# Start-up order of the sync engine's DMA queue in the attention phase: batch-0 key copies, x loads and raw weight loads

A Trainium2 kernel in raw Bass, reviewed for correctness before it was run.

## The reference

~~~python
import numpy as np
import jax
import jax.numpy as jnp
def _softmax(x, axis=-1):
    return jax.nn.softmax(x, axis=axis)
def _gelu(x):
    return jax.nn.gelu(x, approximate=True)
def _silu(x):
    return jax.nn.silu(x)
def _sigmoid(x):
    return jax.nn.sigmoid(x)
def _layernorm(x, axis=-1, eps=1e-05):
    m = jnp.mean(x, axis=axis, keepdims=True)
    v = jnp.var(x, axis=axis, keepdims=True)
    return (x - m) / jnp.sqrt(v + eps)
def _scatter_add(tgt, idx, src, axis=0):
    return tgt.at[idx].add(src)
def _segment_sum(src, seg, n):
    return jax.ops.segment_sum(src, seg, n)
kernel_name = 'mk_seq_postln_d1_jaxref_r4_8599d7'
def setup_inputs(seed: int=0):
    np.random.seed(seed)
    _w = jnp.asarray
    def _L0_attn_setup():
        import jax, jax.numpy as jnp
        import numpy as np
        import math
        E = 256
        H = 64
        B = 4
        S = 512
        key = jax.random.key(seed)
        ks = jax.random.split(key, 9)
        x = jax.random.normal(ks[0], (B, S, E), dtype=jnp.float32)
        def he(k, fan_in, shape):
            return jax.random.normal(k, shape, dtype=jnp.float32) * jnp.sqrt(2.0 / fan_in)
        wq = he(ks[1], E, (E, H))
        bq = jnp.zeros((H,), jnp.float32)
        wk = he(ks[2], E, (E, H))
        bk = jnp.zeros((H,), jnp.float32)
        wv = he(ks[3], E, (E, H))
        bv = jnp.zeros((H,), jnp.float32)
        wo = he(ks[4], H, (H, E))
        bo = jnp.zeros((E,), jnp.float32)
        return {'x': x, 'wq': wq, 'bq': bq, 'wk': wk, 'bk': bk, 'wv': wv, 'bv': bv, 'wo': wo, 'bo': bo}
    _L0_attn_in = _L0_attn_setup()
    def _L0_ffn_setup():
        import jax, jax.numpy as jnp
        import numpy as np
        DIM = 256
        DEPTH = 2
        HEADS = 8
        DIM_HEAD = 64
        WINDOW = 128
        INNER = HEADS * DIM_HEAD
        HID = int(DIM * 4 * 2 / 3)
        B, N = (2, 2048)
        QK_SCALE = 8.0
        def shift_token(t):
            t1, t2 = jnp.split(t, 2, axis=-1)
            t2 = jnp.pad(t2, ((0, 0), (1, 0), (0, 0)))[:, :-1]
            return jnp.concatenate([t1, t2], axis=-1)
        def l2norm(t):
            return t / jnp.clip(jnp.linalg.norm(t, axis=-1, keepdims=True), 1e-12)
        def rotate_half(x):
            x1, x2 = jnp.split(x, 2, axis=-1)
            return jnp.concatenate([-x2, x1], axis=-1)
        def rotary_xpos(q, k):
            n = q.shape[-2]
            half_idx = jnp.arange(0, DIM_HEAD, 2, dtype=jnp.float32)
            inv_freq = 1.0 / 10000.0 ** (half_idx / DIM_HEAD)
            t = jnp.arange(n, dtype=jnp.float32)
            freqs = t[:, None] * inv_freq[None, :]
            freqs = jnp.concatenate([freqs, freqs], axis=-1)
            base = (half_idx + 0.4 * DIM_HEAD) / (1.4 * DIM_HEAD)
            power = (t - n // 2) / float(WINDOW // 2)
            scale = base[None, :] ** power[:, None]
            scale = jnp.concatenate([scale, scale], axis=-1)
            cos, sin = (jnp.cos(freqs), jnp.sin(freqs))
            q = q * cos * scale + rotate_half(q) * sin * scale
            k = k * cos / scale + rotate_half(k) * sin / scale
            return (q, k)
        def local_attention(q, k, v):
            b, h, n, d = q.shape
            w = n // WINDOW
            bq = q.reshape(b, h, w, WINDOW, d) * QK_SCALE
            bk = k.reshape(b, h, w, WINDOW, d)
            bv = v.reshape(b, h, w, WINDOW, d)
            def look_around(t):
                p = jnp.pad(t, ((0, 0), (0, 0), (1, 0), (0, 0), (0, 0)))
                return jnp.concatenate([p[:, :, :w], p[:, :, 1:]], axis=3)
            bk, bv = (look_around(bk), look_around(bv))
            bt = jnp.arange(n).reshape(w, WINDOW)
            btp = jnp.pad(bt, ((1, 0), (0, 0)), constant_values=-1)
            btk = jnp.concatenate([btp[:w], btp[1:]], axis=1)
            sim = jnp.einsum('bhwid,bhwjd->bhwij', bq, bk)
            i = bt[:, :, None]
            j = btk[:, None, :]
            mask = (i < j) | (i > j + WINDOW) | (j == -1)
            sim = jnp.where(mask, -jnp.finfo(sim.dtype).max, sim)
            attn = jax.nn.softmax(sim, axis=-1)
            out = jnp.einsum('bhwij,bhwjd->bhwid', attn, bv)
            return out.reshape(b, h, n, d)
        def _layer(x, wqkv, qs, ksc, wo, lg, lb, w1, b1, w2, b2):
            b, n, _ = x.shape
            h = shift_token(x)
            qkv = h @ wqkv
            q, k, v = jnp.split(qkv, 3, axis=-1)
            to_heads = lambda t: t.reshape(b, n, HEADS, DIM_HEAD).transpose(0, 2, 1, 3)
            q, k, v = (to_heads(q), to_heads(k), to_heads(v))
            q = l2norm(q) * qs
            k = l2norm(k) * ksc
            q, k = rotary_xpos(q, k)
            o = local_attention(q, k, v)
            o = o.transpose(0, 2, 1, 3).reshape(b, n, INNER)
            x = x + o @ wo
            h = shift_token(x)
            mu = h.mean(-1, keepdims=True)
            var = h.var(-1, keepdims=True)
            h = (h - mu) / jnp.sqrt(var + 1e-05) * lg + lb
            h = h @ w1 + b1
            a, g = jnp.split(h, 2, axis=-1)
            h = a * jax.nn.gelu(g, approximate=False)
            x = x + h @ w2 + b2
            return x
        key = jax.random.key(seed)
        ks = jax.random.split(key, 6)
        return {'x': jax.random.normal(ks[0], (B, N, DIM), jnp.float32), 'wqkv': jax.random.normal(ks[1], (DEPTH, DIM, 3 * INNER), jnp.float32) * 0.02, 'q_scale': jnp.ones((DEPTH, DIM_HEAD), jnp.float32), 'k_scale': jnp.ones((DEPTH, DIM_HEAD), jnp.float32), 'wo': jax.random.normal(ks[2], (DEPTH, INNER, DIM), jnp.float32) * 0.02, 'ln_g': jnp.ones((DEPTH, DIM), jnp.float32), 'ln_b': jnp.zeros((DEPTH, DIM), jnp.float32), 'w1': jax.random.normal(ks[3], (DEPTH, DIM, 2 * HID), jnp.float32) * 0.02, 'b1': jnp.zeros((DEPTH, 2 * HID), jnp.float32), 'w2': jax.random.normal(ks[4], (DEPTH, HID, DIM), jnp.float32) * 0.02, 'b2': jnp.zeros((DEPTH, DIM), jnp.float32)}
    _L0_ffn_in = _L0_ffn_setup()
    _d = {'L0_attn_x': _L0_attn_in['x'], 'L0_attn_wq': _L0_attn_in['wq'], 'L0_attn_bq': _L0_attn_in['bq'], 'L0_attn_wk': _L0_attn_in['wk'], 'L0_attn_bk': _L0_attn_in['bk'], 'L0_attn_wv': _L0_attn_in['wv'], 'L0_attn_bv': _L0_attn_in['bv'], 'L0_attn_wo': _L0_attn_in['wo'], 'L0_attn_bo': _L0_attn_in['bo'], 'L0_ffn_wqkv': _L0_ffn_in['wqkv'], 'L0_ffn_q_scale': _L0_ffn_in['q_scale'], 'L0_ffn_k_scale': _L0_ffn_in['k_scale'], 'L0_ffn_wo': _L0_ffn_in['wo'], 'L0_ffn_ln_g': _L0_ffn_in['ln_g'], 'L0_ffn_ln_b': _L0_ffn_in['ln_b'], 'L0_ffn_w1': _L0_ffn_in['w1'], 'L0_ffn_b1': _L0_ffn_in['b1'], 'L0_ffn_w2': _L0_ffn_in['w2'], 'L0_ffn_b2': _L0_ffn_in['b2']}
    _x0 = _d['L0_attn_x']
    _d['L0_attn_x'] = jax.random.normal(jax.random.fold_in(jax.random.key(seed), 1), (8, 1024, 256), dtype=_x0.dtype)
    del _x0
    return _d
def reference(L0_attn_x, L0_attn_wq, L0_attn_bq, L0_attn_wk, L0_attn_bk, L0_attn_wv, L0_attn_bv, L0_attn_wo, L0_attn_bo, L0_ffn_wqkv, L0_ffn_q_scale, L0_ffn_k_scale, L0_ffn_wo, L0_ffn_ln_g, L0_ffn_ln_b, L0_ffn_w1, L0_ffn_b1, L0_ffn_w2, L0_ffn_b2):
    def _L0_attn_ref(x, wq, bq, wk, bk, wv, bv, wo, bo):
        import jax, jax.numpy as jnp
        import numpy as np
        import math
        E = 256
        H = 64
        B = 4
        S = 512
        q = x @ wq + bq
        k = x @ wk + bk
        v = x @ wv + bv
        scale = 1.0 / math.sqrt(H)
        w = jnp.einsum('bqh,bkh->bqk', q, k) * scale
        seq = x.shape[1]
        mask = jnp.triu(jnp.ones((1, seq, seq), dtype=w.dtype), 1) * -100000000000.0
        w = w + mask
        w = jax.nn.softmax(w, axis=-1)
        z = jnp.einsum('bqk,bkh->bqh', w, v)
        z = z @ wo + bo
        return z
    def _L0_ffn_ref(x, wqkv, q_scale, k_scale, wo, ln_g, ln_b, w1, b1, w2, b2):
        import jax, jax.numpy as jnp
        import numpy as np
        DIM = 256
        DEPTH = 2
        HEADS = 8
        DIM_HEAD = 64
        WINDOW = 128
        INNER = HEADS * DIM_HEAD
        HID = int(DIM * 4 * 2 / 3)
        B, N = (2, 2048)
        QK_SCALE = 8.0
        def shift_token(t):
            t1, t2 = jnp.split(t, 2, axis=-1)
            t2 = jnp.pad(t2, ((0, 0), (1, 0), (0, 0)))[:, :-1]
            return jnp.concatenate([t1, t2], axis=-1)
        def l2norm(t):
            return t / jnp.clip(jnp.linalg.norm(t, axis=-1, keepdims=True), 1e-12)
        def rotate_half(x):
            x1, x2 = jnp.split(x, 2, axis=-1)
            return jnp.concatenate([-x2, x1], axis=-1)
        def rotary_xpos(q, k):
            n = q.shape[-2]
            half_idx = jnp.arange(0, DIM_HEAD, 2, dtype=jnp.float32)
            inv_freq = 1.0 / 10000.0 ** (half_idx / DIM_HEAD)
            t = jnp.arange(n, dtype=jnp.float32)
            freqs = t[:, None] * inv_freq[None, :]
            freqs = jnp.concatenate([freqs, freqs], axis=-1)
            base = (half_idx + 0.4 * DIM_HEAD) / (1.4 * DIM_HEAD)
            power = (t - n // 2) / float(WINDOW // 2)
            scale = base[None, :] ** power[:, None]
            scale = jnp.concatenate([scale, scale], axis=-1)
            cos, sin = (jnp.cos(freqs), jnp.sin(freqs))
            q = q * cos * scale + rotate_half(q) * sin * scale
            k = k * cos / scale + rotate_half(k) * sin / scale
            return (q, k)
        def local_attention(q, k, v):
            b, h, n, d = q.shape
            w = n // WINDOW
            bq = q.reshape(b, h, w, WINDOW, d) * QK_SCALE
            bk = k.reshape(b, h, w, WINDOW, d)
            bv = v.reshape(b, h, w, WINDOW, d)
            def look_around(t):
                p = jnp.pad(t, ((0, 0), (0, 0), (1, 0), (0, 0), (0, 0)))
                return jnp.concatenate([p[:, :, :w], p[:, :, 1:]], axis=3)
            bk, bv = (look_around(bk), look_around(bv))
            bt = jnp.arange(n).reshape(w, WINDOW)
            btp = jnp.pad(bt, ((1, 0), (0, 0)), constant_values=-1)
            btk = jnp.concatenate([btp[:w], btp[1:]], axis=1)
            sim = jnp.einsum('bhwid,bhwjd->bhwij', bq, bk)
            i = bt[:, :, None]
            j = btk[:, None, :]
            mask = (i < j) | (i > j + WINDOW) | (j == -1)
            sim = jnp.where(mask, -jnp.finfo(sim.dtype).max, sim)
            attn = jax.nn.softmax(sim, axis=-1)
            out = jnp.einsum('bhwij,bhwjd->bhwid', attn, bv)
            return out.reshape(b, h, n, d)
        def _layer(x, wqkv, qs, ksc, wo, lg, lb, w1, b1, w2, b2):
            b, n, _ = x.shape
            h = shift_token(x)
            qkv = h @ wqkv
            q, k, v = jnp.split(qkv, 3, axis=-1)
            to_heads = lambda t: t.reshape(b, n, HEADS, DIM_HEAD).transpose(0, 2, 1, 3)
            q, k, v = (to_heads(q), to_heads(k), to_heads(v))
            q = l2norm(q) * qs
            k = l2norm(k) * ksc
            q, k = rotary_xpos(q, k)
            o = local_attention(q, k, v)
            o = o.transpose(0, 2, 1, 3).reshape(b, n, INNER)
            x = x + o @ wo
            h = shift_token(x)
            mu = h.mean(-1, keepdims=True)
            var = h.var(-1, keepdims=True)
            h = (h - mu) / jnp.sqrt(var + 1e-05) * lg + lb
            h = h @ w1 + b1
            a, g = jnp.split(h, 2, axis=-1)
            h = a * jax.nn.gelu(g, approximate=False)
            x = x + h @ w2 + b2
            return x
        for l in range(DEPTH):
            x = _layer(x, wqkv[l], q_scale[l], k_scale[l], wo[l], ln_g[l], ln_b[l], w1[l], b1[l], w2[l], b2[l])
        return x
    x = L0_attn_x
    x = _layernorm(x + _L0_attn_ref(x, L0_attn_wq, L0_attn_bq, L0_attn_wk, L0_attn_bk, L0_attn_wv, L0_attn_bv, L0_attn_wo, L0_attn_bo), axis=-1)
    x = _layernorm(x + _L0_ffn_ref(x, L0_ffn_wqkv, L0_ffn_q_scale, L0_ffn_k_scale, L0_ffn_wo, L0_ffn_ln_g, L0_ffn_ln_b, L0_ffn_w1, L0_ffn_b1, L0_ffn_w2, L0_ffn_b2), axis=-1)
    return x
_drawn_inputs = setup_inputs
def setup_inputs(seed=0):
    import zlib
    import numpy as np
    out = dict(_drawn_inputs(seed))
    spreads = {'L0_attn_bq': (0.0, 0.1),
     'L0_attn_bk': (0.0, 0.8),
     'L0_attn_bv': (0.0, 0.1),
     'L0_attn_bo': (0.0, 0.1),
     'L0_ffn_q_scale': (1.0, 0.6),
     'L0_ffn_k_scale': (1.0, 0.6),
     'L0_ffn_ln_g': (1.0, 0.6),
     'L0_ffn_ln_b': (0.0, 0.8),
     'L0_ffn_b1': (0.0, 0.8),
     'L0_ffn_b2': (0.0, 0.1)}
    factors = {}
    for name, (base, spread) in spreads.items():
        noise = np.random.default_rng([zlib.crc32(name.encode()), seed]).standard_normal(out[name].shape)
        drawn = base * np.exp(spread * noise) if base else spread * noise
        out[name] = jnp.asarray(drawn.astype(out[name].dtype))
    for name, factor in factors.items():
        out[name] = (out[name] * factor).astype(out[name].dtype)
    return out
~~~

## The kernel before

This version passed the check below.

Parts that the change does not touch are left out, as marked.

~~~python
from contextlib import ExitStack
import concourse.bass as bass
from concourse import mybir
ALU = mybir.AluOpType
ACT = mybir.ActivationFunctionType
AX = mybir.AxisListType
F32 = mybir.dt.float32
F32R = mybir.dt.float32r
P = 128
B = 8
S = 1024
NW = S // P
E = 256
KE = E // P
D = 64
H = 8
INNER = H * D
DEPTH = 2
HID = E * 4 * 2 // 3
HF = HID // P
HR = HID - HF * P
W1C = 2 * HF + 1
GR = 64
EPS = 1e-5
NORM_FLOOR = 1e-24
BIG = 3e38
MASK1 = 1e11
MASK2 = 1e24
O_QKV, O_WO = 0, KE * 3 * INNER
O_W1 = O_WO + (INNER // P) * E
O_W2 = O_W1 + KE * W1C * P
NWC = O_W2 + (HF + 1) * E
WCH = DEPTH * NWC // B
WPART = WCH // 4
QKV_PARTS = 8
TABW = NW * 4 * D
ROWS = S + 1
PB1 = W1C
NPAR = E + 2 * KE + PB1
def post_norm_block(nc, x, wqk, wv, wo0, bqk, bvo, w_all, b2, par, tab_base, tab_scale, masks, cmask, eye, zrow, out):
    x_d = nc.dram_tensor("x_rows", [(DEPTH * B) * ROWS, E], F32).ap()
    mid_d = nc.dram_tensor("mid_rows", [B * ROWS, P], F32).ap()
    wh_d = nc.dram_tensor("w_high", [P, DEPTH * NWC], F32).ap()
    wl_d = nc.dram_tensor("w_low", [P, DEPTH * NWC], F32).ap()
    tab_d = nc.dram_tensor("rope_tables", [P, TABW], F32).ap()
    with ExitStack() as ctx:
        def sb(name, shape, dt=F32):
            return ctx.enter_context(nc.sbuf_tensor(name, shape, dt))
        shared = dict(
            ident=sb("ident", [P, P]), mask=sb("mask", [P, 2, 2 * P]), b2_s=sb("b2_rows", [P, DEPTH, E]),
            par_s=sb("columns", [P, DEPTH, 2 * KE + W1C]), rope=sb("rope_tab", [P, NW, 4, D]),
            wq_h=sb("wqkv_h", [P, O_WO], F32R), wq_l=sb("wqkv_l", [P, O_WO], F32R))
        attention_phase(nc, x, wqk, wv, wo0, bqk, bvo, w_all, b2, par, tab_base, tab_scale, masks, cmask, eye, zrow,
                        x_d, mid_d, wh_d, wl_d, tab_d, shared)
        layers_phase(nc, x_d, mid_d, wh_d, wl_d, tab_d, out, shared)
def need(engine, semaphore, value):
    if not isinstance(value, int) or value > 0:
        engine.wait_ge(semaphore, value)
def three_pass(pe, out, lhs, rhs, start, stop):
    (lh, ll), (rh, rl) = lhs, rhs
    pe.matmul(out, lh, rh, start=start, stop=False)
    pe.matmul(out, lh, rl, start=False, stop=False)
    return pe.matmul(out, ll, rh, start=False, stop=stop)
def attention_phase(nc, x, wqk, wv, wo0, bqk, bvo, w_all, b2, par, tab_base, tab_scale, masks, cmask, eye, zrow,
                    x_d, mid_d, wh_d, wl_d, tab_d, shared):
    with ExitStack() as ctx:
        def sb(name, shape, dt=F32):
            return ctx.enter_context(nc.sbuf_tensor(name, shape, dt))
        def ps(name, shape):
            return ctx.enter_context(nc.psum_tensor(name, shape, F32))
        def sem(name):
            return ctx.enter_context(nc.semaphore(name))
        x_nat = sb("a_x", [P, 2, NW, E])
        x_bo = sb("a_x_plus_bo", [P, 4, E])
        xT = sb("a_xT", [P, KE, S])
        q_hl = sb("a_q_high_low", [P, 2, S], F32R)
        k_h, k_l = sb("a_k_high_twice", [P, 2, S], F32R), sb("a_k_low_twice", [P, 2, S], F32R)
        v = sb("a_v", [P, 2, NW, D])
        prob = sb("a_prob", [P, 4, S])
        pT = sb("a_pT", [P, 2, NW, P])
        zT = sb("a_zT", [P, 2, P])
        y = sb("a_y", [P, 4, E])
        x1 = sb("a_x1", [P, 2, E])
        raw = sb("a_wraw", [P, WCH])
        raw_h, raw_l = sb("a_wraw_h", [P, WCH], F32R), sb("a_wraw_l", [P, WCH], F32R)
        wqk_s, wv_s, wo_s = sb("a_wqk", [P, KE, P]), sb("a_wv", [P, KE, D]), sb("a_wo_twice", [P, E])
        bqk_s = sb("a_bqk", [P, 1])
        bvo_s = sb("a_bvo", [P, D + E])
        cm = sb("a_cmask", [P, S])
        ident, rope = shared["ident"], shared["rope"]
        tab = sb("a_tab", [P, NW, 4 * D])
        tsc = sb("a_tsc", [P, DEPTH, 4 * D])
        tab1 = sb("a_tab_layer1", [P, NW, 4 * D])
        low = sb("a_low", [P, NW])
        rsum, rinv = sb("a_rsum", [P, NW]), sb("a_rinv", [P, NW])
        stats = sb("a_stats", [P, NW, 6])
        mv = sb("a_mv", [P, NW, 2])
        ve, rstd = sb("a_var_eps", [P, NW]), sb("a_rstd", [P, NW])
        half = sb("a_half", [P, 2])
        score = [ps("a_scoreA", [P, S]), ps("a_scoreB", [P, S])]
        turn = [ps("a_turn0", [P, 512]), ps("a_turn1", [P, 512])]
        pz = ps("a_pz", [P, 512])
        py = ps("a_py", [P, 512])
        x_in = [[sem(f"a_x_in{n}_{m}") for m in range(2)] for n in range(NW // 2)]
        ident_in, w_in, consts_in, tab_in = (sem(f"a_{n}_in") for n in ("ident", "w", "consts", "tab"))
        raw_in = [sem(f"a_raw_in{n}") for n in range(4)]
        shared_in, qkv_in = sem("a_shared_in"), sem("a_wqkv_in")
        x1_out = [sem("a_x1_out0"), sem("a_x1_out1")]
        w_out = [sem(f"a_w_out{n}") for n in range(4)]
        tab_out, zero_out = sem("a_tab_out"), sem("a_zero_out")
        s_half, s_tab, s_wq, s_bq = sem("a_half_set"), sem("a_tab_done"), sem("a_wq_scaled"), sem("a_bq_scaled")
        s_rawh, s_rawl = sem("a_raw_h_done"), sem("a_raw_l_done")
        p_xT, xT_done = sem("a_x_turned"), sem("a_xT_done")
        p_qk, qh_done, ql_done = sem("a_qk_product"), sem("a_q_h_done"), sem("a_q_l_done")
        kh_done, kl_done = sem("a_k_h_done"), sem("a_k_l_done")
        kh_twice, kl_twice = [sem("a_k_h_twice0"), sem("a_k_h_twice1")], [sem("a_k_l_twice0"), sem("a_k_l_twice1")]
        p_v, v_done = sem("a_v_product"), sem("a_v_done")
        p_s, s_low, s_exp = sem("a_score_done"), sem("a_low_done"), sem("a_exp_done")
        p_pT, pT_done = sem("a_p_turned"), sem("a_pT_done")
        p_z, s_rinv, zT_done = sem("a_z_product"), sem("a_rinv_done"), sem("a_zT_done")
        p_y, y_done, xbo_done = sem("a_y_product"), sem("a_y_done"), sem("a_xbo_done")
        s_mv, s_ve, s_rstd, x1_done = sem("a_mv_done"), sem("a_vareps_done"), sem("a_rstd_done"), sem("a_x1_done")
        block = ctx.enter_context(nc.Block())
        pieces_of = [(j + 4) // 4 for j in range(NW)]
        pieces_until = [sum(pieces_of[:j]) for j in range(NW + 1)]
        PIECES = pieces_until[NW]
        LAST = 3
        def all_batches(step):
            for s in range(B + LAST):
                step(lambda lag: s - lag if 0 <= s - lag < B else None)
        def exists(b):
            return b is not None
        @block.sync
        def _(sp):
            def load_x(b, n):
                if exists(b):
                    need(sp, p_xT, 4 * (b - 2) + n + 1)
                    need(sp, xbo_done, NW * (b - 2) + 2 * n + 2)
                    sp.dma_start(x_nat[:, b % 2, 2 * n:2 * n + 2],
                                 x[b * S + 2 * n * P:b * S + (2 * n + 2) * P, :].rearrange("(t p) e -> p t e", p=P))\
                        .then_inc(x_in[n][b % 2], 16)
            def k_high_again(b, n):
                if exists(b):
                    c = slice(n * 512, (n + 1) * 512)
                    sp.wait_ge(kh_done, 2 * b + n + 1)
                    need(sp, p_s, NW * (b - 1))
                    sp.dma_start(k_h[0:D, b % 2, c].bitcast(F32), k_h[D:P, b % 2, c].bitcast(F32)).then_inc(kh_twice[n], 16)
            def k_low_again(b, n):
                if exists(b):
                    c = slice(n * 512, (n + 1) * 512)
                    sp.wait_ge(kl_done, 2 * b + n + 1)
                    sp.dma_start(k_l[0:D, b % 2, c].bitcast(F32), k_l[D:P, b % 2, c].bitcast(F32)).then_inc(kl_twice[n], 16)
            def load_raw(b, n):
                if exists(b):
                    need(sp, s_rawl, 4 * (b - 1) + n + 1)
                    c = slice(n * WPART, (n + 1) * WPART)
                    sp.dma_start(raw[:, c], w_all[:, b * WCH + n * WPART:b * WCH + (n + 1) * WPART]).then_inc(raw_in[n], 16)
            def store_split(b, n):
                if exists(b):
                    at, c = b * WCH + n * WPART, slice(n * WPART, (n + 1) * WPART)
                    sp.wait_ge(s_rawl, 4 * b + n + 1)
                    sp.dma_start(wh_d[:, at:at + WPART], raw_h[:, c].bitcast(F32)).then_inc(w_out[n], 16)
                    sp.dma_start(wl_d[:, at:at + WPART], raw_l[:, c].bitcast(F32)).then_inc(w_out[n], 16)
            def store_x1(b, j):
                if exists(b):
                    sp.wait_ge(x1_done, NW * b + j + 1)
                    row = b * ROWS + 1 + j * P
                    sp.dma_start(x_d[row:row + P, :], x1[:, j % 2]).then_inc(x1_out[j % 2], 16)
            def load_qkv(b, n):
                if b is not None and b >= B - 2:
                    n += 4 * (b - (B - 2))
                    if n == 0:
                        for m in range(4):
                            sp.wait_ge(w_out[m], 32 * (B // 2))
                    c = slice(n * O_WO // QKV_PARTS, (n + 1) * O_WO // QKV_PARTS)
                    sp.dma_start(shared["wq_h"][:, c].bitcast(F32), wh_d[:, c]).then_inc(qkv_in, 16)
                    sp.dma_start(shared["wq_l"][:, c].bitcast(F32), wl_d[:, c]).then_inc(qkv_in, 16)
            sp.dma_start(ident[:], eye).then_inc(ident_in, 16)
            for n in range(NW // 2):
                load_x(0, n)
            sp.dma_start(wqk_s[:], wqk).then_inc(w_in, 16)
            sp.dma_start(bqk_s[:], bqk).then_inc(w_in, 16)
            sp.dma_start(wv_s[:], wv).then_inc(w_in, 16)
            sp.dma_start(bvo_s[:], bvo.partition_broadcast(P)).then_inc(consts_in, 16)
            sp.dma_start(cm[:], cmask).then_inc(consts_in, 16)
            for side in range(2):
                sp.dma_start(wo_s[side * D:(side + 1) * D], wo0).then_inc(consts_in, 16)
            load_x(1, 0)
            load_x(1, 1)
            for n in range(4):
                load_raw(0, n)
            load_x(1, 2)
            load_x(1, 3)
            sp.dma_start(tab[:], tab_base).then_inc(tab_in, 16)
            for layer in range(DEPTH):
                sp.dma_start(tsc[:, layer], tab_scale[layer].partition_broadcast(P)).then_inc(tab_in, 16)
            sp.dma_start(shared["mask"][:], masks).then_inc(shared_in, 16)
            sp.dma_start(shared["par_s"][:], par).then_inc(shared_in, 16)
            for layer in range(DEPTH):
                sp.dma_start(shared["b2_s"][:, layer], b2[layer].partition_broadcast(P)).then_inc(shared_in, 16)
            sp.dma_start(x_d.rearrange("(b r) e -> b r e", r=ROWS)[:, 0, :], zrow).then_inc(zero_out, 16)
            sp.dma_start(mid_d.rearrange("(b r) e -> b r e", r=ROWS)[:, 0, :], zrow[0:B, 0:P]).then_inc(zero_out, 16)
            def step(at):
                if at(1) not in (0, 1):
                    load_x(at(1), 0)
                if at(1) not in (0, 1):
                    load_x(at(1), 1)
                if at(1) not in (0,):
                    load_raw(at(1), 0)
                if at(1) not in (0, 1):
                    load_x(at(1), 2)
                if at(1) not in (0, 1):
                    load_x(at(1), 3)
                store_x1(at(2), 0)
                store_x1(at(2), 1)
                if at(1) not in (0,):
                    load_raw(at(1), 1)
                store_x1(at(2), 2)
                store_x1(at(2), 3)
                k_high_again(at(1), 0)
                if at(1) not in (0,):
                    load_raw(at(1), 2)
                if at(1) not in (0,):
                    load_raw(at(1), 3)
                k_low_again(at(1), 0)
                k_low_again(at(1), 1)
                store_split(at(1), 0)
                load_qkv(at(1), 0)
                k_high_again(at(1), 1)
                store_x1(at(2), 4)
                store_x1(at(2), 5)
                store_x1(at(2), 6)
                store_x1(at(2), 7)
                store_split(at(1), 1)
                load_qkv(at(1), 1)
                store_split(at(1), 2)
                load_qkv(at(1), 2)
                store_split(at(1), 3)
                load_qkv(at(1), 3)
            all_batches(step)
            sp.wait_ge(s_tab, DEPTH * NW)
            sp.dma_start(tab_d, tab1[:]).then_inc(tab_out, 16)
            for j in range(2):
                sp.wait_ge(x1_out[j], 16 * B * NW // 2)
            for n in range(4):
                sp.wait_ge(w_out[n], 32 * B)
            sp.wait_ge(tab_out, 16)
            sp.wait_ge(zero_out, 32)
            sp.wait_ge(shared_in, 16 * (2 + DEPTH))
            sp.wait_ge(qkv_in, 32 * QKV_PARTS)
        @block.gpsimd
        def _(pool):
            pool.memset(half[:], -0.5).then_inc(s_half, 1)
            pool.wait_ge(s_half, 1)
            pool.wait_ge(consts_in, 64)
            def x_plus_bo(b, j):
                if exists(b):
                    if j % 2 == 0:
                        pool.wait_ge(x_in[j // 2][b % 2], 16 * (b // 2 + 1))
                    need(pool, y_done, NW * b + j - 3)
                    pool.tensor_tensor(x_bo[:, j % 4], x_nat[:, b % 2, j], bvo_s[:, D:D + E], ALU.add).then_inc(xbo_done, 1)
            def inverse_std(b, m):
                if exists(b):
                    pool.wait_ge(s_ve, 4 * b + m + 1)
                    pool.tensor_tensor(rstd[:, 2 * m:2 * m + 2], ve[:, 2 * m:2 * m + 2], half[:], ALU.pow).then_inc(s_rstd, 1)
            def raw_low(b, n):
                if exists(b):
                    c = slice(n * WPART, (n + 1) * WPART)
                    pool.wait_ge(s_rawh, 4 * b + n + 1)
                    need(pool, w_out[n], 32 * b)
                    pool.tensor_tensor(raw_l[:, c], raw[:, c], raw_h[:, c].bitcast(F32), ALU.subtract).then_inc(s_rawl, 1)
            def rope_table(b, n):
                if exists(b):
                    layer, window = divmod(2 * b + n, NW)
                    if b == 0 and n == 0:
                        pool.wait_ge(tab_in, 16 * (1 + DEPTH))
                    to = rope[:, window].rearrange("p c d -> p (c d)") if layer == 0 else tab1[:, window]
                    pool.tensor_tensor(to, tab[:, window], tsc[:, layer], ALU.mult).then_inc(s_tab, 1)
            def step(at):
                rope_table(at(2), 1)
                x_plus_bo(at(1), 2)
                inverse_std(at(2), 2)
                x_plus_bo(at(1), 3)
                inverse_std(at(2), 3)
                x_plus_bo(at(1), 4)
                raw_low(at(1), 1)
                raw_low(at(1), 2)
                raw_low(at(1), 3)
                rope_table(at(1), 0)
                x_plus_bo(at(1), 5)
                inverse_std(at(1), 0)
                inverse_std(at(1), 1)
                x_plus_bo(at(1), 6)
                x_plus_bo(at(1), 7)
                x_plus_bo(at(0), 0)
                x_plus_bo(at(0), 1)
                raw_low(at(0), 0)
            all_batches(step)
        @block.scalar
        def _(act):
            def x_out(b, n, bank):
                if exists(b):
                    act.wait_ge(p_xT, 4 * b + n + 1)
                    need(act, p_qk, 2 * (b - 1) + n // 2 + 1)
                    need(act, p_v, 2 * (b - 1) + n // 2 + 1)
                    act.activation(xT[:, :, n * 256:(n + 1) * 256], bank[:].rearrange("p (k t) -> p k t", k=KE),
                                   ACT.Copy).then_inc(xT_done, 1)
            def q_high(b, n, bank):
                if exists(b):
                    if b == 0 and n == 0:
                        act.wait_ge(s_bq, 1)
                    act.wait_ge(p_qk, 2 * b + n + 1)
                    need(act, p_s, NW * (b - 1))
                    act.activation(q_hl[0:D, b % 2, n * 512:(n + 1) * 512], bank[0:D], ACT.Identity,
                                   bias=bqk_s[0:D, 0:1]).then_inc(qh_done, 1)
            def k_high(b, n, bank):
                if exists(b):
                    act.wait_ge(p_qk, 2 * b + n + 1)
                    need(act, p_s, NW * (b - 1))
                    act.activation(k_h[D:P, b % 2, n * 512:(n + 1) * 512], bank[D:P], ACT.Identity,
                                   bias=bqk_s[D:P, 0:1]).then_inc(kh_done, 1)
            def exponential(b, j):
                if exists(b):
                    nk = (j + 1) * P
                    act.wait_ge(s_low, NW * b + j + 1)
                    act.activation(prob[:, j % 4, 0:nk], prob[:, j % 4, 0:nk], ACT.Exp,
                                   bias=low[:, j:j + 1], scale=-1.0, accum_out=rsum[:, j:j + 1]).then_inc(s_exp, 1)
            def probs_out(b, j, n, bank):
                if exists(b):
                    c0, c1 = 4 * n, min(4 * n + 4, j + 1)
                    act.wait_ge(p_pT, PIECES * b + pieces_until[j] + n + 1)
                    need(act, p_z, NW * b + j - 1)
                    act.activation(pT[:, j % 2, c0:c1, :], bank[:, 0:(c1 - c0) * P].rearrange("p (c t) -> p c t", t=P),
                                   ACT.Copy).then_inc(pT_done, 1)
            def raw_high(b, n):
                if exists(b):
                    c = slice(n * WPART, (n + 1) * WPART)
                    act.wait_ge(raw_in[n], 16 * (b + 1))
                    need(act, w_out[n], 32 * b)
                    act.activation(raw_h[:, c], raw[:, c], ACT.Copy).then_inc(s_rawh, 1)
            def step(at):
                exponential(at(2), 3)
                probs_out(at(2), 2, 0, turn[0])
                exponential(at(2), 4)
                probs_out(at(2), 3, 0, turn[0])
                exponential(at(2), 5)
                probs_out(at(2), 4, 0, turn[1])
                probs_out(at(2), 4, 1, turn[0])
                exponential(at(2), 6)
                probs_out(at(2), 5, 0, turn[1])
                probs_out(at(2), 5, 1, turn[0])
                exponential(at(2), 7)
                probs_out(at(2), 6, 0, turn[0])
                probs_out(at(2), 6, 1, turn[1])
                probs_out(at(2), 7, 0, turn[0])
                probs_out(at(2), 7, 1, turn[1])
                x_out(at(1), 0, turn[0])
                x_out(at(1), 1, turn[1])
                x_out(at(1), 2, turn[0])
                q_high(at(1), 0, turn[1])
                k_high(at(1), 0, turn[1])
                x_out(at(1), 3, turn[0])
                raw_high(at(1), 0)
                q_high(at(1), 1, turn[0])
                k_high(at(1), 1, turn[0])
                exponential(at(1), 0)
                raw_high(at(1), 1)
                exponential(at(1), 1)
                raw_high(at(1), 2)
                probs_out(at(1), 0, 0, turn[0])
                probs_out(at(1), 1, 0, turn[0])
                exponential(at(1), 2)
                raw_high(at(1), 3)
            all_batches(step)
        @block.vector
        def _(dve):
            dve.wait_ge(w_in, 48)
            dve.tensor_scalar(wqk_s[:, :, 0:D], wqk_s[:, :, 0:D], -float(D) ** -0.5, None, ALU.mult).then_inc(s_wq, 1)
            dve.tensor_scalar(bqk_s[0:D], bqk_s[0:D], -float(D) ** -0.5, None, ALU.mult).then_inc(s_bq, 1)
            dve.wait_ge(s_bq, 1)
            dve.wait_ge(consts_in, 64)
            def q_low(b, n, bank):
                if exists(b):
                    c = slice(n * 512, (n + 1) * 512)
                    dve.wait_ge(qh_done, 2 * b + n + 1)
                    dve.scalar_tensor_tensor(q_hl[D:P, b % 2, c], bank[0:D], bqk_s[0:D, 0:1],
                                             q_hl[0:D, b % 2, c].bitcast(F32), ALU.add, ALU.subtract).then_inc(ql_done, 1)
            def k_low(b, n, bank):
                if exists(b):
                    c = slice(n * 512, (n + 1) * 512)
                    dve.wait_ge(kh_done, 2 * b + n + 1)
                    dve.scalar_tensor_tensor(k_l[D:P, b % 2, c], bank[D:P], bqk_s[D:P, 0:1],
                                             k_h[D:P, b % 2, c].bitcast(F32), ALU.add, ALU.subtract).then_inc(kl_done, 1)
            def v_out(b, n, bank):
                if exists(b):
                    dve.wait_ge(p_v, 2 * b + n + 1)
                    need(dve, p_z, NW * (b - 1))
                    dve.tensor_tensor(v[:, b % 2, 4 * n:4 * n + 4], bank[:, 0:4 * D].rearrange("p (t d) -> p t d", d=D),
                                      bvo_s[:, 0:D].unsqueeze(1).to_broadcast([P, 4, D]), ALU.add).then_inc(v_done, 1)
            def least(b, j):
                if exists(b):
                    nk = (j + 1) * P
                    dve.wait_ge(p_s, NW * b + j + 1)
                    need(dve, p_pT, PIECES * b + pieces_until[j - 3] if j >= 4 else PIECES * (b - 1) + pieces_until[j + 5])
                    dve.tensor_tensor_reduce(prob[:, j % 4, 0:nk], score[j % 2][:, 0:nk], cm[:, S - nk:S],
                                             1.0, BIG, ALU.add, ALU.min, low[:, j:j + 1]).then_inc(s_low, 1)
            def inverse_sum(b, j):
                if exists(b):
                    dve.wait_ge(s_exp, NW * b + j + 1)
                    dve.reciprocal(rinv[:, j:j + 1], rsum[:, j:j + 1]).then_inc(s_rinv, 1)
            def z_out(b, j):
                if exists(b):
                    rows = D if j == 0 else P
                    dve.wait_ge(p_z, NW * b + j + 1)
                    need(dve, p_y, NW * b + j - 1)
                    dve.tensor_copy(zT[0:rows, j % 2], pz[0:rows, 0:P]).then_inc(zT_done, 1)
            def y_sum(b, j):
                if exists(b):
                    dve.wait_ge(p_y, NW * b + j + 1)
                    dve.wait_ge(xbo_done, NW * b + j + 1)
                    dve.wait_ge(s_rinv, NW * b + j + 1)
                    dve.scalar_tensor_tensor(y[:, j % 4], py[:, 0:E], rinv[:, j:j + 1], x_bo[:, j % 4],
                                             ALU.mult, ALU.add).then_inc(y_done, 1)
            def statistics(b, j):
                if exists(b):
                    dve.wait_ge(y_done, NW * b + j + 1)
                    dve.bn_stats(stats[:, j], y[:, j % 4])
                    dve.drain()
                    dve.bn_aggr(mv[:, j], stats[:, j]).then_inc(s_mv, 1)
# ... lines 430 to 682 left out
TILES = DEPTH * B * NW
LAYER = B * NW
TAIL = 10
class Step:
# ... lines 687 to 694 left out
    def pair(self, lag):
        first = self.tile(2 * lag)
# ... lines 697 to 703 left out
def layers_phase(nc, x_d, mid_d, wh_d, wl_d, tab_d, out, shared):
    with ExitStack() as ctx:
        def sb(name, shape, dt=F32):
            return ctx.enter_context(nc.sbuf_tensor(name, shape, dt))
        def ps(name, shape):
            return ctx.enter_context(nc.psum_tensor(name, shape, F32))
        def sem(name):
            return ctx.enter_context(nc.semaphore(name))
# ... lines 712 to 798 left out
        def _(sp):
# ... lines 800 to 832 left out
            def mid_row(t):
                return (t.batch - t.layer * B) * ROWS + 1 + t.window * P
            def load_x(t):
                if not t:
                    return
                row = t.batch * ROWS + 1 + t.window * P
# ... lines 839 to 867 left out
            def store_x(e):
                if not e:
                    return
                n = e.slot(2)
# ... lines 872 to 879 left out
            def step(st_):
                T, Q = st_.tile, st_.pair
# ... lines 882 to 893 left out
                load_x1(T(4))
                load_x(T(0))
                load_x(T(-1))
                load_shifted(T(3))
                refill("w1", T(4))
# ... lines 899 to 907 left out
        def _(pool):
# ... lines 909 to 966 left out
            def step(st_):
                T, Q = st_.tile, st_.pair
# ... lines 969 to 994 left out
        def _(act):
# ... lines 996 to 1068 left out
            def step(st_):
                T, Q = st_.tile, st_.pair
# ... lines 1071 to 1123 left out
        def _(dve):
# ... lines 1125 to 1274 left out
            def step(st_):
                T, Q = st_.tile, st_.pair
# ... lines 1277 to 1354 left out
        def _(pe):
# ... lines 1356 to 1360 left out
            def arrived(name, tile):
                if tile.is_number(LAYER) or tile.is_number(0) and name not in ("q", "k", "v"):
                    times = tile.layer + (name not in ("q", "k", "v"))
                    pe.wait_ge(w_in[name], (64 if name == "w2" else 32) * times)
            def turn_x(u):
# ... lines 1366 to 1407 left out
            def scores(a, group):
                if not a:
                    return
                if group == 0:
# ... lines 1412 to 1485 left out
            def step(st_):
                T, Q = st_.tile, st_.pair
# ... lines 1488 to 1587 left out
def kernel(**inputs):
# ... lines 1589 to 1616 left out
    angle = np.tile((pos[:, None] * inv_freq[None, :]).astype(f), (1, 2)).astype(np.float64)
    base = ((half_idx + f(0.4 * D)) / f(1.4 * D)).astype(f).astype(np.float64)
    power = ((pos - S // 2) / f(P // 2)).astype(np.float64)
    decay = np.tile(base[None, :] ** power[:, None], (1, 2))
# ... lines 1621 to 1648 left out
    t = {n[3:]: nc.dram_tensor(n, v.shape, F32, kind="ExternalInput").ap() for n, v in arrays.items()}
    out = nc.dram_tensor("out_rows", (B * S, E), F32, kind="ExternalOutput").ap()
# ... lines 1651 to 1654 left out
~~~

## The change

The change shortens the start of the attention phase. The sync queue issues all x loads for batch 1, then the four batch-0 copies that duplicate the high and low key halves onto the lower partitions, and only then the bulk raw-weight, table and parameter loads. The first scores should no longer queue behind large transfers. The in-loop calls are guarded with `at(1) not in (0,)`, so each batch-0 copy is still issued exactly once.

~~~diff
--- before.py
+++ after.py
@@ -186,12 +186,16 @@
             for side in range(2):
                 sp.dma_start(wo_s[side * D:(side + 1) * D], wo0).then_inc(consts_in, 16)
             load_x(1, 0)
             load_x(1, 1)
+            load_x(1, 2)
+            load_x(1, 3)
+            k_high_again(0, 0)
+            k_low_again(0, 0)
+            k_low_again(0, 1)
+            k_high_again(0, 1)
             for n in range(4):
                 load_raw(0, n)
-            load_x(1, 2)
-            load_x(1, 3)
             sp.dma_start(tab[:], tab_base).then_inc(tab_in, 16)
             for layer in range(DEPTH):
                 sp.dma_start(tsc[:, layer], tab_scale[layer].partition_broadcast(P)).then_inc(tab_in, 16)
             sp.dma_start(shared["mask"][:], masks).then_inc(shared_in, 16)
@@ -216,18 +220,22 @@
                 if at(1) not in (0,):
                     load_raw(at(1), 1)
                 store_x1(at(2), 2)
                 store_x1(at(2), 3)
-                k_high_again(at(1), 0)
+                if at(1) not in (0,):
+                    k_high_again(at(1), 0)
                 if at(1) not in (0,):
                     load_raw(at(1), 2)
                 if at(1) not in (0,):
                     load_raw(at(1), 3)
-                k_low_again(at(1), 0)
-                k_low_again(at(1), 1)
+                if at(1) not in (0,):
+                    k_low_again(at(1), 0)
+                if at(1) not in (0,):
+                    k_low_again(at(1), 1)
                 store_split(at(1), 0)
                 load_qkv(at(1), 0)
-                k_high_again(at(1), 1)
+                if at(1) not in (0,):
+                    k_high_again(at(1), 1)
                 store_x1(at(2), 4)
                 store_x1(at(2), 5)
                 store_x1(at(2), 6)
                 store_x1(at(2), 7)
~~~

## The check

The check is the build for the chip, then a run in the instruction-level simulator with its race detector on. The run must end, and the outputs must be finite and agree with the reference within bounds. The ways it can end:

A. it passes
B. a data race: two accesses to the same memory (SBUF, PSUM or DRAM) that nothing orders, a PSUM bank conflict among them
C. a semaphore race: a wait that different increments can meet, or an increment or clear that is not ordered with a wait and can change what the wait sees
D. deadlock or hang: instructions wait on each other for ever, whether the build finds the cycle, the simulator stops, or the run times out
E. NaN or inf turns up in an output or on the way
F. wrong values: finite, but they differ from the reference by more than the check allows
G. a read of memory that was never written or still holds another tile's data, or an access out of bounds
H. the build refuses the kernel: no space, an operand or instruction that the hardware rules do not allow, or a check of the builder such as low-precision accumulation
I. the chip stops the program with an error

## The review, before the run

The edit changes only the order of the SP instruction stream. Addresses, shapes, dtypes and arithmetic stay the same. The main risk is that SP is in order and some moved calls block: a `wait_ge` that used to sit in the loop now stands ahead of start-up loads that other engines need.

**Issue counts.** The prologue issues `k_high_again(0, 0)`, `k_low_again(0, 0)`, `k_low_again(0, 1)` and `k_high_again(0, 1)` once each. The loop skips them when `at(1)` is 0. For `None` the guard is true, but `exists(b)` drops the call. Totals on `kh_twice` and `kl_twice` are unchanged.

**Moved x loads.** For `load_x(1, n)` the thresholds are `4 * (1 - 2) + n + 1` and `8 * (1 - 2) + 2 * n + 2`. At n = 3 both are 0, so `need` emits no wait. The target is slot `b % 2 = 1`, which is fresh. Safe.

**Waits of the moved key copies.** `need(sp, p_s, NW * (b - 1))` is -8 for batch 0 and vanishes. The waits that remain, in SP order, are `kh_done >= 1`, `kl_done >= 1`, `kl_done >= 2` and `kh_done >= 2`. Everything after them on SP, starting with `load_raw(0, 0)`, is issued only once all four are met.

**Who raises them.** `kh_done` is raised by ACT's `k_high`, and `kl_done` by DVE's `k_low`. `k_low(0, 1)` itself waits `kh_done >= 2*0+1+1 = 2`. So SP's third wait, `kl_done >= 2`, needs ACT to have run `k_high(0, 1)`.

**ACT order for batch 0 (s = 1).** The calls on `at(2)` are empty. Then come `x_out` 0, 1, 2, `q_high(at(1), 0, ...)`, `k_high(at(1), 0, ...)`, `x_out(at(1), 3, ...)`, **`raw_high(at(1), 0)`**, and only then `q_high(at(1), 1, ...)` and `k_high(at(1), 1, ...)`. ACT is in order too.

`raw_high(0, 0)` begins with `act.wait_ge(raw_in[n], 16 * (b + 1))`, which is `raw_in[0] >= 16`. The only producer of that semaphore is `load_raw`. For batch 0 that call exists only in the prologue, because the loop guards it with `if at(1) not in (0,)`. It now stands behind the four key copies.

**The cycle.**
- SP stops in `k_low_again(0, 1)` at `kl_done >= 2`, with `kl_done` at most 1.
- DVE's `k_low(0, 1)` needs `kh_done >= 2`, with `kh_done` at most 1.
- ACT's `k_high(0, 1)` is queued behind `raw_high(0, 0)`, which needs `raw_in[0] >= 16`, with `raw_in[0]` at 0.
- `load_raw(0, 0)` is queued on SP behind `k_low_again(0, 1)`.

No timing breaks this. PE order, which is partly hidden, cannot help, since PE does not increment `raw_in`.

In the earlier version `load_raw(0, n)` had no wait (`need` at -4+n+1, at most 0) and came before any key copy, so ACT passed `raw_high(0, 0)` freely.

**Secondary stall.** Pool's step 0 ends with `raw_low(at(0), 0)`, which waits `s_rawh >= 1` from the same `raw_high`. Pool stops as well, after `x_plus_bo(0, 1)`. It is a victim and not a link in the ring.

**Other buffers.** `raw` on its first load has no earlier reader. The `k_h` and `k_l` copies read D:P and write 0:D after the producer's semaphore, as before. The `tab`, `tsc`, `mask`, `par_s` and `b2_s` loads only move later. No PSUM bank use changes. No new unordered pair of accesses appears before the stall, and numerics are untouched.

The place deserving least trust is `k_low_again(0, 1)` standing ahead of `load_raw(0, n)`.

Chances: A 3%, B 1%, C 1%, D 93%, E 0.5%, F 0.5%, G 0.5%, H 0.5%, I 0%.

Forecast: D.

## The result

The version deadlocked.

~~~text
DeadlockException: Deadlock detected!
simulate(): machine quiescent with 40 timeline(s) still parked — deadlock:
  core 0 I-1604: parked on SemWait { wait: SyncWait { sync_type: semaphore, id: 135, ant_name: Some("a_q_h_done"), wait_mode: sem_ge_imm, wait_value: Some(2), wait_reg: None }, receive_overhead_ns: 7 }
  core 0 I-1606: parked on DeviceAcquire { device: Engine { engine: DVE, component: WAIT_STAGE }, role: OTHER, parts: DeviceParts { mask: 65535, mode: 0 } }
  core 0 I-1608: parked on DeviceAcquire { device: Engine { engine: DVE, component: WAIT_STAGE }, role: OTHER, parts: DeviceParts { mask: 65535, mode: 0 } }
  core 0 I-1610: parked on DeviceAcquire { device: Engine { engine: DVE, component: WAIT_STAGE }, role: OTHER, parts: DeviceParts { mask: 65535, mode: 0 } }
  core 0 I-1612: parked on DeviceAcquire { device: Engine { engine: DVE, component: WAIT_STAGE }, role: OTHER, parts: DeviceParts { mask: 65535, mode: 0 } }
  core 0 I-1614: parked on DeviceAcquire { device: Engine { engine: DVE, component: WAIT_STAGE }, role: OTHER, parts: DeviceParts { mask: 65535, mode: 0 } }
  core 0 I-1616: parked on DeviceAcquire { device: Engine { engine: DVE, component: WAIT_STAGE }, role: OTHER, parts: DeviceParts { mask: 65535, mode: 0 } }
  core 0 I-1618: parked on DeviceAcquire { device: Engine { engine: DVE, component: WAIT_STAGE }, role: OTHER, parts: DeviceParts { mask: 65535, mode: 0 } }
  core 0 I-1620: parked on DeviceAcquire { device: Engine { engine: DVE, component: ISSUE_QUEUE }, role: OTHER, parts: DeviceParts { mask: 65535, mode: 0 } }
  core 0 I-3060: parked on DeviceAcquire { device: Engine { engine: PE, component: WAIT_STAGE }, role: OTHER, parts: DeviceParts { mask: 65535, mode: 0 } }
  core 0 I-3060: parked on SemWait { wait: SyncWait { sync_type: semaphore, id: 146, ant_name: Some("a_low_done"), wait_mode: sem_ge_imm, wait_value: Some(1), wait_reg: None }, receive_overhead_ns: 29 }
  core 0 I-3061: parked on DeviceAcquire { device: Engine { engine: PE, component: WAIT_STAGE }, role: OTHER, parts: DeviceParts { mask: 65535, mode: 0 } }
  core 0 I-3063: parked on DeviceAcquire { device: Engine { engine: PE, component: WAIT_STAGE }, role: OTHER, parts: DeviceParts { mask: 65535, mode: 0 } }
  core 0 I-3064: parked on DeviceAcquire { device: Engine { engine: PE, component: WAIT_STAGE }, role: OTHER, parts: DeviceParts { mask: 65535, mode: 0 } }
  core 0 I-3066: parked on DeviceAcquire { device: Engine { engine: PE, component: WAIT_STAGE }, role: OTHER, parts: DeviceParts { mask: 65535, mode: 0 } }
[cut]
~~~

## The repair

A later version passed the same check. Against the failing version:

~~~diff
--- before.py
+++ after.py
@@ -184,23 +184,25 @@
             sp.dma_start(bvo_s[:], bvo.partition_broadcast(P)).then_inc(consts_in, 16)
             sp.dma_start(cm[:], cmask).then_inc(consts_in, 16)
             for side in range(2):
                 sp.dma_start(wo_s[side * D:(side + 1) * D], wo0).then_inc(consts_in, 16)
             load_x(1, 0)
             load_x(1, 1)
             load_x(1, 2)
             load_x(1, 3)
             k_high_again(0, 0)
+            load_raw(0, 0)
             k_low_again(0, 0)
             k_low_again(0, 1)
+            load_raw(0, 1)
             k_high_again(0, 1)
-            for n in range(4):
-                load_raw(0, n)
+            load_raw(0, 2)
+            load_raw(0, 3)
             sp.dma_start(tab[:], tab_base).then_inc(tab_in, 16)
             for layer in range(DEPTH):
                 sp.dma_start(tsc[:, layer], tab_scale[layer].partition_broadcast(P)).then_inc(tab_in, 16)
             sp.dma_start(shared["mask"][:], masks).then_inc(shared_in, 16)
             sp.dma_start(shared["par_s"][:], par).then_inc(shared_in, 16)
             for layer in range(DEPTH):
                 sp.dma_start(shared["b2_s"][:, layer], b2[layer].partition_broadcast(P)).then_inc(shared_in, 16)
             sp.dma_start(x_d.rearrange("(b r) e -> b r e", r=ROWS)[:, 0, :], zrow).then_inc(zero_out, 16)
             sp.dma_start(mid_d.rearrange("(b r) e -> b r e", r=ROWS)[:, 0, :], zrow[0:B, 0:P]).then_inc(zero_out, 16)
~~~

## Why

**The lines.** The change puts `k_high_again(0, 0)`, `k_low_again(0, 0)`, `k_low_again(0, 1)` and `k_high_again(0, 1)` on the sync engine (SP) before `for n in range(4):` / `load_raw(0, n)`. Each copy begins with a wait such as `sp.wait_ge(kl_done, 2 * b + n + 1)`. SP executes in order, so no raw load is issued until all four waits are met.

**Code order.**
- SP: `k_low_again(0, 0)` and `k_low_again(0, 1)` stand before `load_raw(0, 0)`, the only batch-0 producer of `raw_in[0]`. The loop excludes batch 0.
- ACT, batch 0: `q_high(at(1), 0, ...)`, `k_high(at(1), 0, ...)`, `x_out(at(1), 3, ...)`, `raw_high(at(1), 0)`, then `q_high(at(1), 1, ...)` and `k_high(at(1), 1, ...)`.
- DVE: the step order is left out, but the tool's wait helps. `k_low(0, 1)` needs `kh_done >= 2`, and ACT raises that only after `q_high(0, 1)`.

**The cycle.**
1. `raw_high(0, 0)` waits `raw_in[0] >= 16`. The load that would raise it is behind the copies on SP.
2. ACT therefore never reaches `q_high(0, 1)` or `k_high(0, 1)`. `qh_done` and `kh_done` stay at 1.
3. DVE's `q_low(0, 1)` waits `qh_done >= 2*0+1+1 = 2`. That fits the report of I-1604: `a_q_h_done`, `wait_value: Some(2)`, with DVE instructions queued after it. `k_low(0, 1)` cannot have run, so `kl_done` cannot reach 2.
4. SP cannot pass `k_low_again(0, 1)`, which needs `kl_done >= 2`. The ring is closed.

PE's wait on `a_low_done >= 1` is downstream. `least` on DVE raises that semaphore, and DVE is stopped.

In the passing version `load_raw(0, n)` stood before any key copy. Its `need` threshold is `-4 + n + 1`, at most 0, so it emitted no wait.

**The repair.** The line that cures it is `load_raw(0, 0)` placed after `k_high_again(0, 0)` and before both `k_low_again` calls. The one wait ahead of it is `kh_done >= 1`, which `k_high(0, 0)` meets, and ACT runs that before `raw_high(0, 0)`. The raw load then lands, ACT goes on, and `k_low(0, 1)` can run. This removes the cycle; no wait is weakened.

The move of `load_raw(0, 1)` is not needed for the cure; `load_raw(0, 2)` and `load_raw(0, 3)` still stand behind all four key copies. The consumers `raw_high(0, 1)` to `raw_high(0, 3)` come after `k_high(0, 1)` on ACT. Once `kl_done` is 2, `kh_done` is already 2, so `k_high_again(0, 1)` cannot hold SP. Moving `load_raw(0, 0)` alone should suffice (not run). The moved `load_x(1, 2)` and `load_x(1, 3)` emit no waits and are unchanged in the repair.

**Not settled.** The printed list is cut before any SP or ACT entry, so their parked waits come from the code. If DVE orders `k_low(0, 0)` after `q_low(0, 1)`, SP stops one call earlier, at `k_low_again(0, 0)`; the ring then passes through `q_low(0, 1)` and `qh_done`, on the same three engines. Which PE call I-3060 belongs to is also open.

## On a chip

Yes, it would hang on a chip as well: the ring comes from program order on SP, ACT and DVE together with their semaphore waits, and no timing breaks it. The Trainium skill page "Debugging Trainium Hangs" lists an unsatisfiable set of semaphore waits as a cause of hangs and says that an execute which outlives its timeout ends in `NRT_TIMEOUT` or status 1204. No chip run is shown.

## The review in hindsight

The review was right. The deciding step was listing ACT's batch-0 calls in order and seeing `raw_high(at(1), 0)` ahead of `k_high(at(1), 1, ...)`, then asking who still raises `raw_in[0]` once the loop skips batch 0.

The report adds one detail. The review wrote "DVE's `k_low(0, 1)` needs `kh_done >= 2`", which is true but does not say at which call DVE stands. The report names `a_q_h_done` with value 2, which is the wait of `q_low(0, 1)`. Both semaphores are raised behind the same `raw_high(0, 0)`, so the ring is the one the review drew.

It also fixed SP's stop at `k_low_again(0, 1)` with `kl_done` "at most 1". The printed code does not show whether `k_low(0, 0)` had run, because the DVE step is left out. Neither point touches the forecast.

## What to carry to other kernels

When a call with a wait is moved earlier in an in-order engine's stream, list every call that now stands behind it and find who consumes what those calls produce. Then check whether any of those consumers precedes, on its own engine, the increment that the moved wait needs, or one that this increment depends on through the waits of another engine, as `kl_done` on DVE depends on `kh_done` from ACT here. A call without a wait, such as a first load, may still have to come before a blocking one. Equal counts of increments and waits do not show that the order can be executed.
